# A change to a kernel

A Trainium2 kernel in raw Bass. Each change is traced through the code before it is run; then its result is given, and at the end why.

## The inputs

From the reference program:

~~~python
kernel_name = 'mk_conv_preact_d4_conv_nhwc128_r2_9071e2'
~~~

The reference program's inputs, by name, type and shape:

~~~text
x: float32 [16, 48, 48, 64]
L0_conv_Wf: float32 [64, 132]
L0_conv_bf: float32 [132]
L0_conv_k0: float32 [3, 3, 1, 64]
L0_conv_k1: float32 [5, 5, 1, 64]
L0_conv_k2: float32 [7, 7, 1, 64]
L0_conv_Wh: float32 [64, 64]
L0_conv_bh: float32 [64]
L0_conv_gamma: float32 [64]
L0_conv_beta: float32 [64]
L0_conv_Wp: float32 [64, 64]
L0_conv_bp: float32 [64]
L1_conv_ln_w: float32 [64]
L1_conv_ln_b: float32 [64]
L1_conv_w1: float32 [512, 64]
L1_conv_w2: float32 [64, 256]
L2_conv_A_kernel: float32 [64, 7, 7]
L2_conv_B_kernel: float32 [64, 7, 7]
L2_conv_gate_A_kernel: float32 [64, 7, 7]
L2_conv_gate_B_kernel: float32 [64, 7, 7]
L2_conv_W_out: float32 [64, 64]
L2_conv_b_out: float32 [64]
L3_conv_kernel: float32 [3, 3, 64, 64]
L3_conv_bias: float32 [64]
L3_conv_offset_w: float32 [3, 3, 64, 18]
L3_conv_offset_b: float32 [18]
~~~

## The kernel

This version passes the check below. Parts that the changes do not touch are left out, as marked.

~~~python
import concourse.bass as bass
from concourse import mybir
from collections import namedtuple
from contextlib import ExitStack
FP32 = mybir.dt.float32
BF16 = mybir.dt.bfloat16
I32 = mybir.dt.int32
U32 = mybir.dt.uint32
ALU = mybir.AluOpType
ACT = mybir.ActivationFunctionType
AX = mybir.AxisListType
B, H, W, C = 16, 48, 48, 64
HW = H * W
PITCH = W + 4
PP = PITCH + W
NR = H // 2
# ... lines 17 to 37 left out
NI = 4
NGRP = B // NI
# ... lines 40 to 48 left out
        self.eng, self.sem, self.base, self.n = eng, sem, 0, 0
    def start(self, base):
        self.base, self.n = base, 0
# ... lines 52 to 69 left out
class Tensors:
    def __init__(self, nc, ctx, ins, out):
        def sb(name, shape, dt=FP32):
            return ctx.enter_context(nc.sbuf_tensor(name, shape, dt))
# ... lines 74 to 81 left out
        self.x2 = nc.dram_tensor("x2_all", (B, HW, C), FP32).ap()
# ... lines 83 to 112 left out
def phase_prep(nc, T):
    I = T.ins
    with ExitStack() as ctx:
        def sb(name, shape, dt=FP32):
            return ctx.enter_context(nc.sbuf_tensor(name, shape, dt))
        S = sems(nc, ctx, "p_load p_taps p_const p_dve p_pe p_zero p_pad p_toep p_iota")
# ... lines 119 to 148 left out
        ps = ctx.enter_context(nc.psum_tensor("ps", [128, 512], FP32))
# ... lines 150 to 332 left out
class GroupNorm:
    USES = 4 * NI
    def __init__(self, nc, ctx, T):
        def sb(name, shape):
            return ctx.enter_context(nc.sbuf_tensor("gn_" + name, shape, FP32))
# ... lines 338 to 345 left out
        self.S = sems(nc, ctx, "gn_squared gn_reduced gn_summed gn_var gn_std")
    def use(self, G, stage, m):
        return G * self.USES + stage * NI + m
    def of(self, P, offset, m):
        return P.G * self.USES + 2 * NI + 2 * P.first + offset + m
    def act_square(self, act, xs, sq, i):
        upto(act, self.S.gn_reduced, i)
        self.nc.scalar.activation(sq, xs, ACT.Square).then_inc(self.S.gn_squared, 1)
    def act_std(self, act, np_, i):
        act.wait_ge(self.S.gn_var, i + 1)
        self.nc.scalar.activation(self.rs[0:np_, :], self.m2[0:np_, :], ACT.Sqrt).then_inc(self.S.gn_std, 1)
    def pe_sum(self, pe, ps, np_, i):
        pe.wait_ge(self.S.gn_reduced, i + 1)
        ones = self.T.onesp if np_ == PP else self.T.onesg
        return self.nc.tensor.matmul(ps[0:np_, :], ones[0:np_, 0:np_], self.red[0:np_, :], start=True, stop=True).then_inc(self.S.gn_summed, 1)
# ... lines 361 to 363 left out
    def dve_sums(self, dve, np_, xs, sq, i):
        v = self.nc.vector
        v.tensor_reduce(self.red[0:np_, 0:C], xs.rearrange("p j c -> p c j"), AX.X, ALU.add)
        dve.wait_ge(self.S.gn_squared, i + 1)
        v.tensor_reduce(self.red[0:np_, C:2 * C], sq.rearrange("p j c -> p c j"), AX.X, ALU.add).then_inc(self.S.gn_reduced, 1)
    def dve_var(self, dve, link, ps, np_, i):
        v = self.nc.vector
        dve.wait_ge(self.S.gn_summed, i + 1)
        ms, m2 = self.ms[0:np_, :], self.m2[0:np_, :]
        link(v.tensor_reduce(ms, ps[0:np_, :].rearrange("p (g t) -> p g t", t=2), AX.X, ALU.add))
        mean, sqm = self.ms[0:np_, 0:NG], self.ms[0:np_, NG:C]
        link(v.tensor_tensor(m2, mean, mean, ALU.mult))
        link(v.scalar_tensor_tensor(m2, m2, -1.0, sqm, ALU.mult, ALU.add))
        v.tensor_scalar(m2, m2, 0.0, 1e-5, ALU.max, ALU.add).then_inc(self.S.gn_var, 1)
    def dve_scale(self, dve, link, np_, i, kept=None):
# ... lines 379 to 383 left out
        a, d = (self.a[0:np_, :], self.d[0:np_, :]) if kept is None else (kept[:, 0, :], kept[:, 1, :])
        v.tensor_copy(a.rearrange("p (g t) -> p g t", t=2), bc(rs, g2, 2))
        link(v.scalar_tensor_tensor(d.rearrange("p (g t) -> p g t", t=2), bc(self.ms[0:np_, 0:NG], g2, 2), -1.0,
                                    bc(rs, g2, 2), ALU.mult, ALU.mult))
    def rows(self, ap, np_, tiles):
        return bc(ap[0:np_, :], [np_, tiles, C], 1)
def pair_dma(nc, eng, tile, dram, n, sem, load):
    for h, part in enumerate(halves(tile)):
        side = dram[bass.ds(n, 1), h, :, :, :].rearrange("a w r c -> (a w) r c")
        with nc.allow_non_contiguous_dma(reason="256-byte rows"):
            eng.dma_start(part, side).then_inc(sem, 16) if load else eng.dma_start(side, part).then_inc(sem, 16)
def bank(t, np_, shape):
    n = 1
    for k in shape:
        n *= k
    names = " ".join("abc"[:len(shape)])
    sizes = dict(zip("abc", shape))
    return t[0:np_, 0:n].rearrange(f"p ({names}) -> p {names}", **sizes)
def split_mm(nc, ps, lhs, rhs, start=True, stop=True):
    m = lhs.shape[1]
    nc.tensor.matmul(ps[0:64], lhs[:, 0:64], rhs, start=start, stop=stop)
    return nc.tensor.matmul(ps[64:m], lhs[:, 64:m], rhs, start=start, stop=stop)
def split_mm_32(nc, ps, lhs, rhs):
    for m in range(0, lhs.shape[1], 32):
        last = nc.tensor.matmul(ps[m:m + 32], lhs[:, m:m + 32], rhs, start=True, stop=True)
    return last
def conv_mms(nc, ps, lhs_of, rhs_of, reach):
    for k, off in enumerate(range(-reach, reach + 1)):
        last = nc.tensor.matmul(ps, lhs_of(off), rhs_of(off), start=(k == 0), stop=(off == reach))
    return last
class Stages:
    COUNT = 6
    def __init__(self, nc, ctx):
        self.sem = sems(nc, ctx, "stage").stage
    def enter(self, eng, G, i):
        upto(eng, self.sem, 4 * (G * self.COUNT + i))
# ... lines 420 to 441 stand in the diff
        S = self.S
        pair_dma(self.nc, sp, self.xs[:, m % 2, :, :], self.xd, G * NI + m, (S.a_x_in0, S.a_x_in1)[m % 2], True)
    def first(self, sp, G):
        S = self.S
        for u in range(2):
            sp.dma_start(self.xs[W:PITCH, u, :, :].rearrange("p r c -> p (r c)"), self.T.zgap[:, 0:NR * C]).then_inc((S.a_x_in0, S.a_x_in1)[u], 16)
        self.load(sp, G, 0)
        self.load(sp, G, 1)
    def sp(self, sp, G, k, copied):
        nc, T, S = self.nc, self.T, self.S
        k, p = divmod(k, 3)
        if p:
            return
        q_out = (S.a_q_out0, S.a_q_out1)
        def store(m):
            sp.wait_ge(S.a_q_free, 16 * G + 4 * m + 4)
            pair_dma(nc, sp, self.qs[:, m % 2, :, :], self.qd, G * NI + m, q_out[m % 2], False)
        if k == 0:
            self.st.enter(sp, G, 0)
            if G == 0:
                self.first(sp, 0)
        if 1 <= k <= 2:
            sp.wait_ge(S.a_used, NI * G + k)
            self.load(sp, G, k + 1)
        if G == 0 and k < 4:
            n, c = C // 4, C // 4 * k
            sp.dma_start(T.zlw[c:c + n, :, :], apv(T.zl0, c * ZL0, [[ZL0, n], [0, W], [1, ZL0]])).then_inc(copied[k], 16)
        if k >= 2:
            store(k - 2)
        if k == 3:
            self.after.first(sp, G)
        if k == 5:
# ... lines 474 to 489 stand in the diff
            for g in range(6):
                act.wait_ge(S.a_xt_full, 24 * G + 6 * m + g + 1)
                ps = self.pst[g % 2]
# ... lines 493 to 499 stand in the diff
        if 1 <= k <= NI and p:
            if m >= 2 and p == 1:
                act.wait_ge(q_out[m % 2], 64 * G + 32)
            for g in (0, 1) if p == 1 else (2, 3):
                act.wait_ge(S.a_q_full, 16 * G + 4 * m + g + 1)
                dst = T.R[:, C:C + 4, m, R0 + 6 * g:R0 + 6 * g + 6].rearrange("p c r -> p r c")
                nc.scalar.activation(dst, self.psq[:, :, C:C + 4], ACT.Copy)
                nc.scalar.activation(self.qs[:, m % 2, 6 * g:6 * g + 6, :], self.psq[:, :, 0:C], ACT.Copy).then_inc(S.a_q_free, 1)
                if g % 2 == 0:
                    between()
        if k == NI and p == 2:
            act.wait_ge(S.a_q_free, 16 * (G + 1))
            self.st.leave(act)
    def pe(self, pe, G, k):
        nc, T, S, gn = self.nc, self.T, self.S, self.gn
        k, p = divmod(k, 3)
        m = k - 1
        if k == 0 and p == 0:
            self.st.enter(pe, G, 0)
        if 1 <= k <= NI and p == 0:
            pe.wait_ge(S.a_xn, NI * G + m + 1)
            for g in range(6):
                upto(pe, S.a_xt_free, 24 * G + 6 * m + g - 1)
# ... lines 523 to 529 stand in the diff
                pe.wait_ge(S.a_xt_free, 24 * G + 6 * m + -(-(6 * g + 6) // 4))
                upto(pe, S.a_q_free, 16 * G + 4 * m + g)
                for i in range(6):
                    last = split_mm(nc, self.psq[:, i, :], self.xt[:, 6 * g + i, :], T.wf[:, 0:C + 4])
                last.then_inc(S.a_q_full, 1)
                if g < 3:
                    pe.wait_ge(S.a_xt_free, 24 * G + 6 * m + 2 * g + 2)
                    upto(pe, S.a_c_free, 12 * G + 3 * m + g)
                    for i in range(8):
                        last = split_mm(nc, self.psc[:, i, :], self.xt[:, 8 * g + i, :], T.wf[:, C + 4:2 * C + 4])
                    last.then_inc(S.a_c_full, 1)
        if k == NI and p == 2:
            pe.wait_ge(S.a_q_full, 16 * (G + 1))
# ... lines 543 to 549 stand in the diff
        if k == 0 and p == 0:
            self.st.enter(dve, G, 0)
# ... lines 552 to 560 stand in the diff
        if 1 <= k <= NI and p:
            for g in (0, 1) if p == 1 else (2,):
                dve.wait_ge(S.a_c_full, 12 * G + 3 * m + g + 1)
                dst = T.R[:, 0:C, m, R0 + 8 * g:R0 + 8 * g + 8].rearrange("p c r -> p r c")
                v.tensor_copy(dst, self.psc).then_inc(S.a_c_free, 1)
        if k < NI and p == 2:
            gn.dve_scale(dve, link, PP, i)
            xu = self.xn[:, k % 2, :, 0:C]
            v.tensor_tensor(xu, self.xs[:, k % 2, :, :], gn.rows(gn.a, PP, NR), ALU.mult).then_inc(S.a_used, 1)
            dve.wait_ge(S.a_used, NI * G + k + 1)
            v.tensor_tensor(xu, xu, gn.rows(gn.d, PP, NR), ALU.add).then_inc(S.a_xn, 1)
        if k == NI and p == 2:
            dve.wait_ge(S.a_c_free, 12 * (G + 1))
            self.st.leave(dve)
class StageB:
    STEPS = [8] * 19
    def __init__(self, nc, ctx, tmp, T, st, pb):
        def sb(name, shape, dt=FP32):
            return tmp.enter_context(nc.sbuf_tensor("b_" + name, shape, dt))
        self.nc, self.T, self.st = nc, T, st
        self.S = sems(nc, ctx, "b_t00 b_t01 b_t10 b_t11 b_t20 b_t21 b_gap b_zero b_zlw0 b_zlw1 b_zlw2 b_zlw3 b_halo b_c0 b_c1 b_c2 b_g0 b_g1 b_g2 b_acc b_mean b_ctx b_gt")
        S = self.S
        self.t_in = ((S.b_t00, S.b_t01), (S.b_t10, S.b_t11), (S.b_t20, S.b_t21))
        self.copied = (S.b_zlw0, S.b_zlw1, S.b_zlw2, S.b_zlw3)
        self.full, self.done = (S.b_c0, S.b_c1, S.b_c2), (S.b_g0, S.b_g1, S.b_g2)
        self.b1 = sb("x1", [PP, 4, 16, NR + 4])
        self.b2 = sb("x2", [PP, 3, 16, NR + 4])
        self.b3 = sb("x3", [PP, 2, 16, NR])
        self.tmp = sb("tmp", [PP, 4, NI, NR])
        self.csum = sb("csum", [PP, C, NI])
        sb("hole", [PP, 6144])
        self.tt = sb("tt", [PP, 2, OB[2] + 4 * LB[2]])
        self.ps = [bank(pb[l], PP, (16, NR)) for l in range(3)]
        self.psg = bank(pb[0], C, (NI,))
    def load(self, sp, l, q):
        T = self.T
        n = KS0[l] * PITCH
# ... lines 598 to 622 left out
    def sp(self, sp, G, k):
        S = self.S
# ... lines 625 to 631 left out
        if k == 16:
            self.after.first(sp, G)
# ... lines 634 to 636 left out
        nc, T, S = self.nc, self.T, self.S
# ... lines 638 to 670 left out
        nc, T, S = self.nc, self.T, self.S
# ... lines 672 to 696 left out
        nc, T, S, v = self.nc, self.T, self.S, self.nc.vector
# ... lines 698 to 723 left out
class StageC:
    STEPS = [2, 8, 8, 4] + [8, 9, 12, 8] * (NI - 1) + [8, 9, 7, 6] + [8, 2, 7, 1]
    def __init__(self, nc, ctx, tmp, T, st, gn, pb):
        def sb(name, shape, dt=FP32):
            return tmp.enter_context(nc.sbuf_tensor("c_" + name, shape, dt))
        self.nc, self.T, self.st, self.gn = nc, T, st, gn
        self.S = sems(nc, ctx, "c_x_in0 c_x_in1 c_q_in0 c_q_in1 c_t_full c_t_free c_gw c_gwr c_m_full c_m_free c_xo c_sq c_var c_std c_aug c_x1 c_out0 c_out1")
        self.ct = sb("ct", [C + 2, NR, PP])
        self.sq = sb("sq", [PP, NR, C])
# ... lines 733 to 736 left out
        sb("hole", [PP, 464])
        self.xs = sb("xs", [PP, 2, NR, C])
# ... lines 739 to 741 left out
        self.pst = [bank(pb[k], C + 2, (4, PP)) for k in range(2)]
        self.psm = [bank(pb[2 + k], PP, (8, C)) for k in range(2)]
        self.psw = pb[4]
        self.psn = pb[4][:, 2 * C:4 * C]
# ... lines 746 to 750 left out
        base = 0 if k == 0 else per + 2 * per * (k - 1)
        return base if second or k == 0 else base + per
    def load_q(self, sp, G, m):
        S = self.S
        pair_dma(self.nc, sp, self.qs[:, m % 2, :, :], self.qd, G * NI + m, (S.c_q_in0, S.c_q_in1)[m % 2], True)
    def load_x(self, sp, G, m):
        S = self.S
        pair_dma(self.nc, sp, self.xs[:, m % 2, :, :], self.xd, G * NI + m, (S.c_x_in0, S.c_x_in1)[m % 2], True)
    def first(self, sp, G):
        S = self.S
        for u in range(2):
            for t, sem in ((self.qs, (S.c_q_in0, S.c_q_in1)), (self.xs, (S.c_x_in0, S.c_x_in1))):
# ... lines 763 to 766 left out
    def sp(self, sp, G, k):
        nc, S = self.nc, self.S
# ... lines 769 to 777 left out
        if k >= 2:
            m = k - 2
            sp.wait_ge(S.c_x1, NI * G + m + 1)
            pair_dma(nc, sp, self.xs[:, m % 2, :, :], self.od, G * NI + m, out[m % 2], False)
            if m < 2:
                sp.wait_ge(out[m % 2], 64 * G + 32)
                sp.wait_ge(self.gn.S.gn_reduced, self.gn.use(G, 1, m) + 1)
                self.load_x(sp, G, m + 2)
        if k == 3:
            self.after.load(sp, G, 0)
        if k == 4:
            self.after.load(sp, G, 1)
        if k == 5:
            for u in range(2):
                sp.wait_ge(out[u], 64 * (G + 1))
            self.after.load(sp, G, 2)
            self.st.leave(sp)
    def pe(self, pe, G, k):
        nc, T, S, gn = self.nc, self.T, self.S, self.gn
# ... lines 797 to 809 left out
        if k >= 2 and p == 0:
            gn.pe_sum_wide(pe, self.psn, gn.use(G, 1, k - 2))
        if k < NI and p == 1:
            upto(pe, S.c_gwr, NI * G + k)
            if k >= 2:
                pe.wait_ge(gn.S.gn_var, gn.use(G, 1, k - 2) + 1)
# ... lines 816 to 839 left out
    def act(self, act, G, k, between):
        nc, T, S, gn = self.nc, self.T, self.S, self.gn
# ... lines 842 to 861 left out
        if k < NI and p == 2:
            act.wait_ge(S.c_xo, NI * G + k + 1)
            nc.scalar.activation(self.sq[:, :, :], self.xo[:, u, :, 0:C], ACT.Square).then_inc(S.c_sq, 1)
# ... lines 865 to 867 left out
        if 1 <= k <= NI and p == 3:
            act.wait_ge(S.c_x1, NI * G + k)
            gn.act_square(act, self.xs[:, (k - 1) % 2, :, :], self.sq[:, :, :], gn.use(G, 1, k - 1))
        if k >= 2 and p == 0:
            gn.act_std(act, 128, gn.use(G, 1, k - 2))
        if k == NI and p == 1:
            self.after.square_h(act, G, 0)
        if k == NI and p == 2:
            self.after.std_h(act, G, 0)
        if k == NI + 1 and p == 0:
            self.after.layer_norm(act, G, 0)
# ... lines 879 to 881 left out
    def dve(self, dve, link, G, k):
        nc, T, S, gn, v = self.nc, self.T, self.S, self.gn, self.nc.vector
        x_in, q_in = (S.c_x_in0, S.c_x_in1), (S.c_q_in0, S.c_q_in1)
# ... lines 885 to 887 left out
        if 1 <= k <= NI and p == 2:
            m, m2 = k - 1, self.turns(k, True, 3)
            u = m % 2
            dve.wait_ge(x_in[u], 80 * G + 16 + 32 * (m // 2 + 1))
            if m:
                dve.wait_ge(gn.S.gn_reduced, gn.use(G, 1, m - 1) + 1)
            for g in range(3):
                dve.wait_ge(S.c_m_full, 24 * G + m2 + g + 1)
                v.tensor_tensor(self.sq[:, 8 * g:8 * g + 8, :], self.psm[(m2 + g) % 2],
                                bc(self.rs[:, u, 8 * g:8 * g + 8], [PP, 8, C], 2), ALU.mult).then_inc(S.c_m_free, 1)
            dve.wait_ge(S.c_m_free, 24 * G + m2 + 3)
            v.tensor_tensor(self.xs[:, u, :, :], self.xs[:, u, :, :], self.sq[:, :, :], ALU.add).then_inc(S.c_x1, 1)
# ... lines 900 to 902 left out
        if k < NI and p == 2:
# ... lines 904 to 914 left out
            link(v.tensor_reduce(s2, self.sq[:, :, :], AX.X, ALU.add))
# ... lines 916 to 921 left out
        if 1 <= k <= NI and p == 3:
            gn.dve_sums(dve, PP, self.xs[:, (k - 1) % 2, :, :], self.sq[:, :, :], gn.use(G, 1, k - 1))
        if k >= 2 and p == 0:
            gn.dve_var(dve, link, self.psn, 128, gn.use(G, 1, k - 2))
        if k >= 2 and p == 1:
            gn.dve_scale(dve, link, 128, gn.use(G, 1, k - 2), T.norm1[:, k - 2, :, :])
        if k == NI and p == 1:
            self.after.normalise(dve, link, G, 0)
        if k == NI and p == 3:
            self.after.rstd_h(dve, link, G, 0)
        if k == NI + 1 and p == 2:
            self.after.h_scaled(dve, link, G, 0)
        if k == NI + 1 and p == 3:
            self.st.leave(dve)
class StageL:
    HEAD = 2
    PER = 7
    STEPS = [6, 8] + [14, 7, 10, 10, 10, 9, 8] * (NI - 1) + [14, 8, 6, 10, 10, 8, 12] + [1]
    F = 4 * C
    def __init__(self, nc, ctx, tmp, T, st, gn, pb):
        def sb(name, shape, dt=FP32):
            return tmp.enter_context(nc.sbuf_tensor("l_" + name, shape, dt))
        F = self.F
        self.nc, self.T, self.st, self.gn = nc, T, st, gn
        self.S = sems(nc, ctx, "l_in0 l_in1 l_in2 l_xn l_sqh l_var l_std l_rstd l_ln l_hq l_tr_free l_tr_full l_ab_full l_relu l_fs l_gs l_g "
                               "l_gq l_o_full l_o_free l_x2 l_out0 l_out1")
        S = self.S
# ... lines 949 to 964 left out
        self.xs = sb("xs", [128, 3, J, C])
        T.norm1 = sb("norm1", [128, NI, 2, C])
        self.ptr = [pb[k][:, :].bitcast(BF16)[:, 0:768].rearrange("p (a b) -> p a b", a=6) for k in range(2)]
        self.pab = [bank(pb[k], 128, (2, F)) for k in range(4)]
        self.pso = bank(pb[4], 128, (6, C))
        self.lin = (S.l_in0, S.l_in1, S.l_in2)
        self.sd, self.od = (t.rearrange("b (j p) c -> b p j c", p=128) for t in (T.x1, T.x2))
    def load(self, sp, G, m):
        with self.nc.allow_non_contiguous_dma(reason="256-byte rows"):
            src = self.sd[bass.ds(G * NI + m, 1), :, :, :].rearrange("a p j c -> (a p) j c")
            sp.dma_start(self.xs[:, m % 3, :, :], src).then_inc(self.lin[m % 3], 16)
    def loaded(self, eng, G, m):
        eng.wait_ge(self.lin[m % 3], 16 * (NI // 3 * (m // 3) + 1) + 16 * (2 if m % 3 == 0 else 1) * G)
    def sp(self, sp, G, k):
        nc, T, S = self.nc, self.T, self.S
# ... lines 980 to 983 left out
        if k >= self.HEAD + self.PER and p == 2 or m == NI:
            m -= 1
            sp.wait_ge(S.l_x2, NI * G + m + 1)
            with nc.allow_non_contiguous_dma(reason="256-byte rows"):
                sp.dma_start(self.od[bass.ds(G * NI + m, 1), :, :, :].rearrange("a p j c -> (a p) j c"), self.xs[:, m % 3, :, :]).then_inc(out[m % 2], 16)
# ... lines 989 to 991 left out
        if k == len(self.STEPS) - 2:
            sp.wait_ge(S.l_gq, 2 * NI * (G + 1))
            self.after.patches(sp, G * NI, 0)
            sp.wait_ge(out[0], 32 * (G + 1))
            sp.wait_ge(out[1], 32 * G + 16)
            self.after.load_x(sp, G * NI + 1, 1)
        if k == len(self.STEPS) - 1:
# ... lines 999 to 1002 left out
        nc, T, S, gn = self.nc, self.T, self.S, self.gn
# ... lines 1004 to 1065 left out
        nc, S = self.nc, self.S
# ... lines 1067 to 1069 left out
        nc, S = self.nc, self.S
# ... lines 1071 to 1073 left out
        nc, S = self.nc, self.S
# ... lines 1075 to 1078 left out
    def normalise(self, dve, link, G, m):
        nc, T, S, gn, v = self.nc, self.T, self.S, self.gn, self.nc.vector
        xn, shape = self.xn[:, :, :], [128, J, C]
        self.loaded(dve, G, m)
        link(v.tensor_tensor(xn, self.xs[:, m % 3, :, :], gn.rows(T.norm1[:, m, 0, :], 128, J), ALU.mult))
# ... lines 1084 to 1093 left out
        nc, T, S, gn, v = self.nc, self.T, self.S, self.gn, self.nc.vector
# ... lines 1095 to 1099 left out
        nc, T, S, gn, v = self.nc, self.T, self.S, self.gn, self.nc.vector
# ... lines 1101 to 1109 left out
        nc, T, S, gn = self.nc, self.T, self.S, self.gn
# ... lines 1111 to 1177 left out
    def dve(self, dve, link, G, k):
        nc, T, S, gn, v = self.nc, self.T, self.S, self.gn, self.nc.vector
# ... lines 1180 to 1209 left out
        def result(m, q):
# ... lines 1211 to 1215 left out
            xs = self.xs[:, m % 3, :, :]
            v.tensor_tensor(xs, xs, self.ot[:, :, :], ALU.add).then_inc(S.l_x2, 1)
# ... lines 1218 to 1251 left out
class StageD:
# ... lines 1253 to 1256 left out
    def __init__(self, nc, ctx, tmp, T, st, gn, pb):
        def sb(name, shape, dt=FP32):
            return tmp.enter_context(nc.sbuf_tensor("d_" + name, shape, dt))
        self.nc, self.T, self.st, self.gn = nc, T, st, gn
        self.S = sems(nc, ctx, "n_in0 n_in1 n_done n_out d_wd0 d_wd1 d_kept d_x0 d_x1 d_conv d_c d_e d_bt d_ga d_gc d_abs d_exp d_sp d_h d_at d_e2 d_zz")
        S = self.S
        self.x_in, self.p_in = (S.n_in0, S.n_in1), (S.d_x0, S.d_x1)
# ... lines 1264 to 1268 left out
        self.xs = [t[:, :, :] for t in (xs0, xs1)]
        self.xo = sb("xo", [NH, HC, 4, C])
        self.c1 = self.px[0:C, 0, 0, 0:6, :].rearrange("p b c -> p (b c)")
        self.sq, self.eg = T.spare, T.gate
        self.ab = T.spare.rearrange("p j c -> p (j c)").rearrange("p (c k) -> p c k", c=C)
        self.psx = [t.rearrange("p (c k) -> p c k", k=64) for t in (pb[0][0:NPAT, :], pb[1][0:NPAT, :])]
        self.pga = pb[2][0:WIN, 0:256].rearrange("p (c k) -> p c k", k=4)
        self.pgt = pb[2][0:C, 256:256 + 4 * WIN].rearrange("p (a b k) -> p a b k", a=2, b=2)
        self.psn = pb[4][:, 6 * C:8 * C]
    def load_x(self, sp, i, m):
        xs, d, sem = self.xs[m % 2], self.T.x2[i], self.x_in[m % 2]
        row = list(xs.ap[0])[0]
        for h, w0, n, x in ((0, 3, NR + 3, 0), (0, 0, 3, W - 3), (1, 0, NR + 3, NR - 3), (1, NR + 3, 3, 0)):
            dst = apv(xs, h * row + w0 * C, [[2 * row, H], [1, n * C]])
            sp.dma_start(dst, apv(d, x * C, [[W * C, H], [1, n * C]])).then_inc(sem, 16)
    def patches(self, sp, i, m):
        S = self.S
# ... lines 1286 to 1293 left out
        nc, T, S = self.nc, self.T, self.S
# ... lines 1295 to 1348 left out
    def pe(self, pe, P, k):
        nc, T, S, gn = self.nc, self.T, self.S, self.gn
# ... lines 1351 to 1365 left out
        if k < 2 and p == 0:
            gn.pe_sum(pe, self.psn, NH, gn.of(P, 0, k))
        if 0 <= m < P.n:
# ... lines 1369 to 1372 left out
            if k < P.n and p == 2:
                gn.pe_sum(pe, self.psn, NH, gn.of(P, 0, k))
# ... lines 1375 to 1395 left out
    def act(self, act, P, k, between):
        nc, T, S, gn = self.nc, self.T, self.S, self.gn
        k, p = divmod(k, 4)
        m, n = k - 2, k - 1
        def square():
            act.wait_ge(self.x_in[k % 2], 64 * (P.base // 2 + k // 2 + 1))
            if m >= 1:
                act.wait_ge(S.d_h, P.base + m)
            gn.act_square(act, self.xs[k % 2][:, 3:NR + 3, :], self.sq, gn.of(P, 0, k))
# ... lines 1405 to 1411 left out
        if k < 2 and p == 0:
            square()
        if not 0 <= m < P.n:
            between()
        if k < 2 and p == 0:
            gn.act_std(act, NH, gn.of(P, 0, k))
        if 0 <= m < P.n:
# ... lines 1419 to 1421 left out
            if p == 0 and k < P.n:
                square()
            if p == 2 and k < P.n:
                gn.act_std(act, NH, gn.of(P, 0, k))
# ... lines 1426 to 1453 left out
    def dve(self, dve, link, P, k):
        nc, T, S, gn, v = self.nc, self.T, self.S, self.gn, self.nc.vector
        k, p = divmod(k, 4)
        m = k - 2
        xs = self.xs[k % 2]
        def sums():
            dve.wait_ge(self.x_in[k % 2], 64 * (P.base // 2 + k // 2 + 1))
            gn.dve_sums(dve, NH, xs[:, 3:NR + 3, :], self.sq, gn.of(P, 0, k))
        def normalise():
            i = gn.of(P, 0, k)
            gn.dve_scale(dve, link, NH, i)
            link(v.tensor_tensor(xs, xs, gn.rows(gn.a, NH, NR + 6), ALU.mult))
            upto(dve, S.n_out, 224 * (P.base + k))
            src = apv(xs, 0, [list(xs.ap[0]), [C, HC], [PC * C, 4], [1, C]])
# ... lines 1468 to 1472 left out
        if k < 2 and p == 0:
            sums()
            gn.dve_var(dve, link, self.psn, NH, gn.of(P, 0, k))
            normalise()
        if 0 <= m < P.n:
            for c in (2 * p, 2 * p + 1):
                turn = 8 * (P.base + m) + c
                dve.wait_ge(S.d_e, turn + 1)
                v.tensor_tensor(T.H[:, P.first + m, 8 * c:8 * c + 8, :], self.psx[c % 2][:, :, NPOS:2 * NPOS], self.eg[:, c % 2, :, :], ALU.mult)\
                    .then_inc(S.d_bt, 1)
                if c == 0 and m >= 1:
                    self.final(dve, P, m - 1)
                if c == 3 and k < P.n:
                    sums()
                if c == 5 and k < P.n:
                    gn.dve_var(dve, link, self.psn, NH, gn.of(P, 0, k))
            if k < P.n and p == 3:
                normalise()
        if m == P.n and p == 0:
            self.final(dve, P, P.n - 1)
        if k == P.n + 2 and p == 0:
            dve.wait_ge(S.d_gc, P.base + P.turn + P.n + 1)
            ap = bc(T.apatch[:, :, :, :, :].rearrange("c a r b w -> c (a r b w)"), [C, P.n, 96], 1)
            c1, zz = self.c1[:, 0:96 * P.n], T.zz[:, 96 * P.first:96 * (P.first + P.n)]
            z4 = zz.rearrange("c (m k) -> c m k", m=P.n)
            v.tensor_tensor(z4, z4, ap, ALU.mult).then_inc(S.d_at, 1)
            dve.wait_ge(S.d_e2, P.turn + 1)
            link(v.tensor_scalar(c1, zz, -1.0, 1.0, ALU.mult, ALU.add))
            link(v.scalar_tensor_tensor(zz, c1, 1.0, zz, ALU.add, ALU.mult))
            link(v.tensor_tensor(c1, c1, c1, ALU.mult))
            link(v.scalar_tensor_tensor(zz, c1, 1.0, zz, ALU.add, ALU.mult))
            link(v.tensor_tensor(c1, c1, c1, ALU.mult))
            link(v.scalar_tensor_tensor(zz, c1, 1.0, zz, ALU.add, ALU.mult))
            v.tensor_scalar(zz, zz, 256.0 / 255.0, None, ALU.mult).then_inc(S.d_zz, 1)
            dve.wait_ge(S.d_zz, P.turn + 1)
            self.st.leave(dve)
    def final(self, dve, P, m):
        T, S, v = self.T, self.S, self.nc.vector
        i = P.base + m
        dve.wait_ge(S.d_sp, i + 1)
        h = T.H[:, P.first + m, :, :]
        v.scalar_tensor_tensor(h, h, 0.0, self.ab, ALU.max, ALU.add).then_inc(S.d_h, 1)
        dve.wait_ge(S.d_h, i + 1)
# ... lines 1516 to 1522 stand in the diff
        self.nc, self.T, self.st, self.gn = nc, T, st, gn
        self.S = sems(nc, ctx, "f_in0 f_in1 f_pad f_one f_ta_full f_ta_free f_zz f_m_full f_m_free f_y_full f_y_free f_x3 f_xn f_dup f_off f_o_free "
                               "f_idx f_cw f_x3_out f_edge f_table f_i_out")
        S = self.S
        self.x_in = (S.f_in0, S.f_in1)
        self.xs = sb("xs", [NH, 2, NR, C])
        self.sq = sb("sq", [NH, NR, C])
        self.xn = sb("xn", [NH, NR, 2, C])
        self.ht = sb("ht", [C + 2, HW])
        self.xall = sb("xall", [128, 2, 2 * XW])
        self.xlr = [self.xall[:, u, 0:XW] for u in range(2)]
        self.xc = [self.xall[0:C + 1, u, XW:2 * XW] for u in range(2)]
        self.ys = sb("ys", [128, 3, J, 18])
        self.pos = sb("pos", [128, J, KK, 2])
        self.fl = sb("fl", [128, J, KK, 2])
        self.wf = sb("wf", [128, J, KK, 2])
        self.idf = sb("idf", [128, J, KK])
        self.idx = sb("idx", [128, J * KK], U32)
        self.cw = sb("cw", [128, J, KK, 4])
        self.pth = [pb[k][0:C, 0:3 * NPAT].rearrange("p (i a b) -> p i a b", i=3, a=BR) for k in range(2)]
        self.pta = [bank(pb[k], 128, (4, NH)) for k in range(2)]
        self.pm = bank(pb[2], NH, (8, C))
        self.py = bank(pb[3], 128, (J // 2, 54))
        self.po = bank(pb[4], 128, (J, KK, 2))
        self.psn = pb[4][:, J * KK * 2:J * KK * 2 + 2 * C]
        self.tab = [t.rearrange("(y x) k -> y x k", y=H + 1) for t in T.table]
    @staticmethod
    def table_of(P, k):
        return k // 3 if k % 3 == 2 and k // 3 < P.n else None
    @staticmethod
    def placed(P, k):
        return k // 3 - 2 if k % 3 == 2 and 2 <= k // 3 < P.n + 2 else None
    @staticmethod
    def turn_h(j):
        return 0 if j == 0 else 14 * j - 6
    @staticmethod
    def turn_x(P, m):
        return 14 * m + 16 if m < P.n - 1 else 14 * m + 8
    def sp(self, sp, P, k):
        nc, T, S = self.nc, self.T, self.S
# ... lines 1563 to 1565 left out
        def load(m):
            sp.dma_start(self.xs[:, m % 2, :, :], side(T.x2, m)).then_inc(self.x_in[m % 2], 16)
        def table(m):
            xn = self.xn[:, :, 0, :]
            row = list(xn.ap[0])
            for dy in range(2):
                for dx in range(2):
                    for h in range(2):
                        dst = self.tab[P.base + m][1 - dy:1 - dy + H, 1 - dx + NR * h:1 - dx + NR * h + NR, (2 * dy + dx) * C:(2 * dy + dx + 1) * C]
                        src = apv(xn, h * row[0], [[2 * row[0], H], [2 * C, NR], [1, C]])
                        with nc.allow_non_contiguous_dma(reason="256-byte rows"):
                            sp.dma_start(dst, src).then_inc(S.f_table, 16)
        def edges(m):
            t = self.tab[P.base + m].rearrange("y x (k c) -> y x k c", k=4)
            with nc.allow_non_contiguous_dma(reason="borders"):
                for y, k0 in ((0, 0), (H, 2)):
                    sp.dma_start(t[y, :, k0:k0 + 2, :].rearrange("x k c -> x (k c)"), apv(T.zgap, 0, [[2 * C, W + 1], [1, 2 * C]])).then_inc(S.f_edge, 16)
                for k4 in range(4):
                    y, x = (1 if k4 < 2 else 0), (0 if k4 % 2 == 0 else W)
                    sp.dma_start(t[y:y + H, x, k4, :], apv(T.zgap, 0, [[C, H], [1, C]])).then_inc(S.f_edge, 16)
        if k == 0:
            self.st.enter(sp, P.G, P.stage + 1)
            load(0)
            load(1)
            for u in range(2):
                sp.dma_start(self.xall[:, u, :], T.xpad).then_inc(S.f_pad, 16)
        if k == 1:
            for m in range(P.n):
                edges(m)
        if p == 2 and j < P.n:
            sp.wait_ge(S.f_x3, P.base + j + 1)
            sp.dma_start(side(T.x3, j), self.xs[:, j % 2, :, :]).then_inc(S.f_x3_out, 16)
            sp.wait_ge(S.f_xn, P.base + j + 1)
            table(j)
            if j + 2 < P.n:
                sp.wait_ge(S.f_x3_out, 16 * (P.base + j + 1))
                load(j + 2)
        if p == 2 and 2 <= j < P.n + 2:
            m = j - 2
            n = P.base + m
            sp.wait_ge(S.f_idx, P.base + m + 1)
# ... lines 1607 to 1613 stand in the diff
            sp.wait_ge(S.f_table, 128 * (P.base + P.n))
            sp.wait_ge(S.f_edge, 96 * (P.base + P.n))
            sp.wait_ge(S.f_i_out, 32 * (P.base + P.n))
            self.st.leave(sp)
    def pe(self, pe, P, k):
        nc, T, S, gn = self.nc, self.T, self.S, self.gn
        ident = T.ident[0:NH, 0:NH]
        j, p = divmod(k, 3)
        a, b, c = j, j - 1, j - 2
        def h_turn(m, g):
            upto(pe, S.f_ta_free, 14 * P.base + self.turn_h(m) + g - 1)
            for i in range(3):
                last = nc.tensor.transpose(self.pth[g % 2][:, i, :, :].rearrange("p a b -> p (a b)"), T.H[:, P.first + m, :, 3 * g + i], ident)
            last.then_inc(S.f_ta_full, 1)
        def x_turn(g):
            if g == 0:
                pe.wait_ge(S.f_dup, P.base + b + 1)
                pe.wait_ge(S.f_pad, 32 * (P.turn + 1))
            upto(pe, S.f_ta_free, 14 * P.base + self.turn_x(P, b) + g - 1)
            for i in range(4):
                last = nc.tensor.transpose(self.pta[g % 2][:, i, :], self.xn[:, 4 * g + i, :, :].rearrange("p a c -> p (a c)"), ident)
            last.then_inc(S.f_ta_full, 1)
        def out_turn(g):
            if g == 0:
                pe.wait_ge(S.f_zz, P.base + a + 1)
            upto(pe, S.f_m_free, 3 * (P.base + a) + g)
            hv = self.ht[:, :].rearrange("c (p j) -> c j p", j=NR)
            for i in range(8):
                last = split_mm_32(nc, self.pm[:, i, :], hv[:, 8 * g + i, :], T.wo[:, :])
            last.then_inc(S.f_m_full, 1)
        def taps(half, n0, n1):
            if n0 == 0:
                if half == 0:
                    pe.wait_ge(S.f_ta_free, 14 * P.base + self.turn_x(P, c) + 6)
                upto(pe, S.f_y_free, 2 * (P.base + c) + half)
            for t in range(n0, n1):
                t0 = PAD + 128 * (J // 2 * half + t)
# ... lines 1651 to 1655 left out
        def combine():
            pe.wait_ge(S.f_y_free, 2 * (P.base + c) + 2)
            upto(pe, S.f_o_free, P.base + c)
# ... lines 1659 to 1662 left out
            last.then_inc(S.f_off, 1)
        if k == 0:
            self.st.enter(pe, P.G, P.stage + 1)
            pe.wait_ge(S.f_one, P.turn + 1)
        new, mid, old = a < P.n, 0 <= b < P.n, 0 <= c < P.n
        if k == 0:
            for g in range(8):
                h_turn(0, g)
        if p == 0:
            if old:
                taps(0, 0, 9)
            if mid:
                x_turn(0)
                x_turn(1)
        if p == 1:
            if new:
                out_turn(0)
            if mid:
                x_turn(2)
            if old:
                taps(1, 0, 4)
            if new:
                out_turn(1)
            if mid:
                x_turn(3)
            if old:
                taps(1, 4, 9)
            if new:
                out_turn(2)
            if mid:
                x_turn(4)
                x_turn(5)
        if p == 2:
            if old:
                combine()
            if new:
                gn.pe_sum(pe, self.psn, NH, gn.of(P, P.n, a))
# ... lines 1700 to 1705 stand in the diff
    def act(self, act, P, k, between):
        nc, T, S, gn = self.nc, self.T, self.S, self.gn
        j, p = divmod(k, 3)
        a, b, c = j, j - 1, j - 2
        def taps(half):
            act.wait_ge(S.f_y_full, 2 * (P.base + c) + half + 1)
            upto(act, S.f_off, P.base + c)
            dst = self.ys[:, :, J // 2 * half:J // 2 * half + J // 2, :].rearrange("p d t k -> p t d k")
            nc.scalar.activation(dst, self.py.rearrange("p t (d k) -> p t d k", d=3), ACT.Copy).then_inc(S.f_y_free, 1)
        def moves(g):
            if g == 0:
                if b < 2:
                    act.wait_ge(S.f_pad, 32 * (P.turn + 1))
                else:
                    act.wait_ge(S.f_y_full, 2 * (P.base + b - 1))
            act.wait_ge(S.f_ta_full, 14 * P.base + self.turn_x(P, b) + g + 1)
            def move(p0, shift, j0, j1, q0, qs):
                t = (self.xlr if shift else self.xc)[b % 2][p0:p0 + C, :]
                n = (NH - q0 + qs - 1) // qs
                dst = apv(t, PAD + shift + 4 * g + j0 + NR * q0, [list(t.ap[0]), [1, j1 - j0], [NR * qs, n]])
                return nc.scalar.activation(dst, self.pta[g % 2][p0:p0 + C, j0:j1, q0:NH:qs], ACT.Copy)
            move(0, 0, 0, 4, 0, 1)
            if g < 5:
                move(0, 1, 0, 4, 0, 1)
            else:
                move(0, 1, 0, 3, 0, 1)
                move(0, 1, 3, 4, 0, 2)
            if g:
                last = move(C, -1, 0, 4, 0, 1)
            else:
                move(C, -1, 1, 4, 0, 1)
                last = move(C, -1, 0, 1, 1, 2)
            last.then_inc(S.f_ta_free, 1)
        def h_moves(m):
            if m:
                act.wait_ge(S.f_m_full, 3 * (P.base + m))
            for g in range(8):
# ... lines 1743 to 1747 left out
        if k == 0:
            self.st.enter(act, P.G, P.stage + 1)
        new, mid, old = a < P.n, 0 <= b < P.n, 0 <= c < P.n
        if k == 0:
            h_moves(0)
        if p == 0:
            if new:
                between()
            if old:
                taps(0)
                if not new:
                    between()
            if mid:
                moves(0)
                moves(1)
        if p == 1:
            if not mid and new:
                between()
            if mid:
                moves(2)
                between()
                moves(3)
            if old:
                taps(1)
                if not mid:
                    between()
            if new:
                act.wait_ge(S.f_x3, P.base + a + 1)
                gn.act_square(act, self.xs[:, a % 2, :, :], self.sq[:, :, :], gn.of(P, P.n, a))
            if mid:
                moves(4)
                moves(5)
        if p == 2 or k == 3 * P.n + 6:
            between()
        if p == 2 and new:
            gn.act_std(act, NH, gn.of(P, P.n, a))
            if a + 1 < P.n:
# ... lines 1785 to 1790 stand in the diff
    def dve(self, dve, link, P, k):
        nc, T, S, gn, v = self.nc, self.T, self.S, self.gn, self.nc.vector
        j, p = divmod(k, 3)
        xs = self.xs[:, j % 2, :, :]
        if k == 0:
            self.st.enter(dve, P.G, P.stage + 1)
            v.memset(self.ht[C:C + 2, :], 1.0).then_inc(S.f_one, 1)
        if k == 0:
            self.corners(dve, P, 0)
        if p == 1 and j < P.n:
            dve.wait_ge(self.x_in[j % 2], 16 * (P.base // 2 + j // 2 + 1))
            for g in range(3):
                dve.wait_ge(S.f_m_full, 3 * (P.base + j) + g + 1)
                v.tensor_tensor(xs[:, 8 * g:8 * g + 8, :], xs[:, 8 * g:8 * g + 8, :], self.pm, ALU.add).then_inc(S.f_m_free, 1)
            dve.wait_ge(S.f_m_free, 3 * (P.base + j) + 3)
            dve.sem_inc(S.f_x3, 1)
            gn.dve_sums(dve, NH, xs, self.sq[:, :, :], gn.of(P, P.n, j))
        if p == 2 and j < P.n:
            i = gn.of(P, P.n, j)
            gn.dve_var(dve, link, self.psn, NH, i)
            gn.dve_scale(dve, link, NH, i)
            upto(dve, S.f_table, 128 * (P.base + j))
            if j:
                dve.wait_ge(S.f_ta_full, 14 * P.base + self.turn_x(P, j - 1) + 6)
            xn = self.xn[:, :, 0, :]
            link(v.tensor_tensor(xn, xs, gn.rows(gn.a, NH, NR), ALU.mult))
            v.tensor_tensor(xn, xn, gn.rows(gn.d, NH, NR), ALU.add).then_inc(S.f_xn, 1)
            dve.wait_ge(S.f_xn, P.base + j + 1)
            if j + 1 < P.n:
# ... lines 1820 to 1825 stand in the diff
        T, S, v = self.T, self.S, self.nc.vector
        dve.wait_ge(S.f_ta_free, 14 * P.base + self.turn_h(m) + 8)
        hd, zz = self.ht[0:C, :], T.zz[:, 96 * (P.first + m):96 * (P.first + m) + 96].rearrange("c (a r b w) -> c a r b w", a=2, r=PR, b=2)
        for a in range(2):
            at = apv(hd, a * (H - PR) * W, [list(hd.ap[0]), [W, PR], [W - PC, 2], [1, PC]])
            last = v.tensor_tensor(at, at, zz[:, a, :, :, :], ALU.mult)
        last.then_inc(S.f_zz, 1)
    def places(self, dve, link, P, m):
        nc, T, S, v = self.nc, self.T, self.S, self.nc.vector
        MAGIC = 1.5 * 2.0 ** 23
        dve.wait_ge(S.f_off, P.base + m + 1)
        upto(dve, S.f_i_out, 32 * (P.base + m))
        pos, fl, wf, wm = (a[:, :, :, :] for a in (self.pos, self.fl, self.wf, self.pos))
        idf = self.idf[:, :, :]
        v.tensor_tensor(pos, self.po, T.grid[:, :, :, :], ALU.add).then_inc(S.f_o_free, 1)
        dve.wait_ge(S.f_o_free, P.base + m + 1)
        link(v.tensor_scalar(pos, pos, -1.0, float(H), ALU.max, ALU.min))
        link(v.tensor_scalar(fl, pos, MAGIC, MAGIC, ALU.add, ALU.subtract))
        link(v.tensor_tensor(wf, fl, pos, ALU.is_gt))
        link(v.tensor_tensor(fl, fl, wf, ALU.subtract))
        link(v.tensor_scalar(fl, fl, float(H - 1), None, ALU.min))
        link(v.tensor_tensor(wf, pos, fl, ALU.subtract))
        link(v.tensor_scalar(wm, wf, -1.0, 1.0, ALU.mult, ALU.add))
        link(v.scalar_tensor_tensor(idf, fl[:, :, :, 0], float(W + 1), fl[:, :, :, 1], ALU.mult, ALU.add))
        link(v.tensor_scalar(idf, idf, float(W + 2), None, ALU.add))
        v.tensor_copy(self.idx[:, :], idf.rearrange("p j k -> p (j k)")).then_inc(S.f_idx, 1)
        for c, (a, b) in enumerate(((wm, wm), (wm, wf), (wf, wm), (wf, wf))):
            last = v.tensor_tensor(self.cw[:, :, :, c], a[:, :, :, 0], b[:, :, :, 1], ALU.mult)
        last.then_inc(S.f_cw, 1)
        dve.wait_ge(S.f_cw, P.base + m + 1)
class Deform:
    TILES = B * J
    PARTS = ((0, 4), (4, KK))
    NB = 2
    def __init__(self, nc, ctx, T, pv, pw, pc):
        def sb(name, shape, dt=FP32):
            return ctx.enter_context(nc.sbuf_tensor("e_" + name, shape, dt))
        self.nc, self.T = nc, T
        self.S = sems(nc, ctx, "e_i_in0 e_i_in1 e_xr_in0 e_xr_in1 e_cw e_g0a e_g0b e_g1a e_g1b e_vw e_add e_v_full e_v_free e_o_full e_res e_out e_one")
        S = self.S
# ... lines 1866 to 1883 left out
        nc, T, S, f = self.nc, self.T, self.S, F.S
# ... lines 1885 to 1899 left out
        nc, S = self.nc, self.S
# ... lines 1901 to 1904 left out
        nc, T, S = self.nc, self.T, self.S
# ... lines 1906 to 1919 left out
        nc, T, S = self.nc, self.T, self.S
# ... lines 1921 to 1930 left out
        nc, T, S = self.nc, self.T, self.S
# ... lines 1932 to 1944 left out
        nc, S = self.nc, self.S
# ... lines 1946 to 1952 left out
        nc, S, v = self.nc, self.S, self.nc.vector
# ... lines 1954 to 1977 left out
        S, v = self.S, self.nc.vector
# ... lines 1979 to 1989 left out
    for G, group in enumerate(sizes):
# ... lines 1991 to 1996 left out
PARTS = parts_of([(NI,)] * (NGRP - 1) + [(2, 2)])
def sequence():
    order = []
    for G, group in enumerate(PARTS):
        for s, kind in enumerate((StageA, StageB, StageC, StageL)):
            for k, w in enumerate(kind.STEPS):
# ... lines 2003 to 2005 left out
        for c, P in enumerate(group):
# ... lines 2007 to 2015 left out
    for s, P, k, w in steps:
# ... lines 2017 to 2056 left out
    for s, P, k, w in steps:
# ... lines 2058 to 2075 left out
def body(nc, T):
    with ExitStack() as ctx:
        pb = [ctx.enter_context(nc.psum_tensor(f"e_p{n}", [128, 512], FP32)) for n in ("v", "w", "c")]
        E = Deform(nc, ctx, T, *pb)
        gn = GroupNorm(nc, ctx, T)
# ... lines 2081 to 2094 left out
        for n, stage in enumerate(stages):
            stage.after = stages[(n + 1) % len(stages)]
# ... lines 2097 to 2167 left out
~~~

## The check

Each version is built for the chip and then run in the instruction-level simulator with its race detector on. The run must end, and the outputs must be finite and agree with the reference within bounds. A version can fail by a data race, a semaphore race, a deadlock, NaN or inf, wrong values, a read of memory that it has not written, or a refusal by the build. The simulator fills memory that was never written with NaN and refuses most reads of bytes that still belong to an earlier tile.

## Change 1, to the kernel above

~~~diff
--- before.py
+++ after.py
@@ -420,22 +420,22 @@
     def leave(self, eng):
         eng.sem_inc(self.sem, 1)
 class StageA:
-    STEPS = [12, 4, 4] + [12, 8, 7] * (NI - 1) + [8, 6, 6] + [1, 1, 1]
+    STEPS = [4, 4, 4] + [12, 8, 7] * (NI - 1) + [8, 6, 6] + [1, 1, 1]
     def __init__(self, nc, ctx, tmp, T, st, gn, pb):
         def sb(name, shape, dt=FP32):
             return tmp.enter_context(nc.sbuf_tensor("a_" + name, shape, dt))
         self.nc, self.T, self.st, self.gn = nc, T, st, gn
         self.S = sems(nc, ctx, "a_x_in0 a_x_in1 a_used a_xn a_xt_full a_xt_free a_q_full a_c_full a_q_free a_c_free a_q_out0 a_q_out1")
-        self.sq = sb("sq", [PP, NR, C])
         self.xn = sb("xn", [PP, 2, NR, C + 1])
         self.xt = sb("xt", [C + 1, NR, PP])
         self.qs = sb("qs", [PP, 2, NR, C])
-        sb("hole", [PP, 12400])
+        sb("hole", [PP, 13936])
         self.xs = sb("xs", [PP, 2, NR, C])
+        self.sq = sb("sq", [PP, NR, C])
         self.pst = [bank(pb[k], C + 1, (4, PP)) for k in range(2)]
         self.psq = bank(pb[2], PP, (6, C + 4))
         self.psc = bank(pb[3], PP, (8, C))
-        self.psn = pb[4][:, 0:2 * C]
+        self.psn = pb[4][:, 6 * C:8 * C]
         self.xd = T.ins["x"].rearrange("b (r h) w c -> b h w r c", h=2)
         self.qd = T.q.rearrange("b (r h w) c -> b h w r c", h=2, w=W)
     def load(self, sp, G, m):
@@ -474,16 +474,22 @@
             for u in range(2):
                 sp.wait_ge(q_out[u], 64 * (G + 1))
             self.st.leave(sp)
+    def square(self, act, G, m):
+        act.wait_ge((self.S.a_x_in0, self.S.a_x_in1)[m % 2], 80 * G + 16 + 32 * (m // 2 + 1))
+        self.gn.act_square(act, self.xs[:, m % 2, :, :], self.sq[:, :, :], self.gn.use(G, 0, m))
+    def sums(self, dve, G, m):
+        dve.wait_ge((self.S.a_x_in0, self.S.a_x_in1)[m % 2], 80 * G + 16 + 32 * (m // 2 + 1))
+        self.gn.dve_sums(dve, PP, self.xs[:, m % 2, :, :], self.sq[:, :, :], self.gn.use(G, 0, m))
     def act(self, act, G, k, between):
         nc, T, S, gn = self.nc, self.T, self.S, self.gn
-        x_in, q_out = (S.a_x_in0, S.a_x_in1), (S.a_q_out0, S.a_q_out1)
+        q_out = (S.a_q_out0, S.a_q_out1)
         k, p = divmod(k, 3)
         m = k - 1
         if k == 0 and p == 0:
             self.st.enter(act, G, 0)
         if k < NI and p == 0:
-            act.wait_ge(x_in[k % 2], 80 * G + 16 + 32 * (k // 2 + 1))
-            gn.act_square(act, self.xs[:, k % 2, :, :], self.sq[:, :, :], gn.use(G, 0, k))
+            if k or G == 0:
+                self.square(act, G, k)
             if k == 0:
                 between()
         if 1 <= k <= NI and p == 0:
@@ -493,7 +499,7 @@
                 nc.scalar.activation(self.xt[:, 4 * g:4 * g + 4, :], ps, ACT.Copy).then_inc(S.a_xt_free, 1)
                 if g == 0:
                     between()
-        if k < NI and p == 1:
+        if k < NI and p == 1 and (k or G == 0):
             gn.act_std(act, PP, gn.use(G, 0, k))
         if k > NI or (k == 0 and p):
             between()
@@ -523,7 +529,7 @@
                 for i in range(4):
                     last = nc.tensor.transpose(self.pst[g % 2][:, i, :], self.xn[:, m % 2, 4 * g + i, :], T.ident[0:PP, 0:PP])
                 last.then_inc(S.a_xt_full, 1)
-        if k < NI and p == 0:
+        if k < NI and p == 0 and (k or G == 0):
             gn.pe_sum(pe, self.psn, PP, gn.use(G, 0, k))
         if 1 <= k <= NI and p:
             for g in (0, 1) if p == 1 else (2, 3):
@@ -543,7 +549,6 @@
             self.st.leave(pe)
     def dve(self, dve, link, G, k):
         nc, T, S, gn, v = self.nc, self.T, self.S, self.gn, self.nc.vector
-        x_in = (S.a_x_in0, S.a_x_in1)
         k, p = divmod(k, 3)
         m = k - 1
         i = gn.use(G, 0, min(k, NI - 1))
@@ -552,9 +557,8 @@
             v.memset(self.xn[:, :, :, C:C + 1], 1.0)
             v.memset(T.R[:, 0:C, :, 0:R0], 0.0)
             v.memset(T.R[:, 0:C, :, R0 + NR:R0 + NR + 2], 0.0)
-        if k < NI and p == 0:
-            dve.wait_ge(x_in[k % 2], 80 * G + 16 + 32 * (k // 2 + 1))
-            gn.dve_sums(dve, PP, self.xs[:, k % 2, :, :], self.sq[:, :, :], i)
+        if k < NI and p == 0 and (k or G == 0):
+            self.sums(dve, G, k)
             gn.dve_var(dve, link, self.psn, PP, i)
         if k == 1 and p == 0:
             self.after.zeros(dve, G)
@@ -1516,7 +1520,7 @@
 class StageF:
     @staticmethod
     def steps(n):
-        return [10, 14, 6] + [16, 22, 6] + [22, 26, 6] * (n - 2) + [16, 20, 6] + [12, 10, 8] + [1]
+        return [10, 14, 6] + [16, 22, 6] + [22, 26, 6] * (n - 2) + [16, 20, 6] + [12, 14, 10] + [1]
     def __init__(self, nc, ctx, tmp, T, st, gn, pb):
         def sb(name, shape, dt=FP32):
             return tmp.enter_context(nc.sbuf_tensor("f_" + name, shape, dt))
@@ -1607,7 +1611,7 @@
             sp.dma_start(T.idx[bass.ds(n, 1), :, :].rearrange("a p k -> (a p) k"), self.idx[:, :]).then_inc(S.f_i_out, 16)
             sp.wait_ge(S.f_cw, P.base + m + 1)
             sp.dma_start(T.cw[bass.ds(n, 1), :, :].rearrange("a p k -> (a p) k"), self.cw[:, :, :, :].rearrange("p j k c -> p (j k c)")).then_inc(S.f_i_out, 16)
-        if k == 3 * P.n + 3 and P.G + 1 < NGRP:
+        if k == 3 * P.n + 1 and P.G + 1 < NGRP:
             self.after.first(sp, P.G + 1)
         if k == 3 * P.n + 6:
             sp.wait_ge(S.f_x3_out, 16 * (P.base + P.n))
@@ -1700,6 +1704,9 @@
             if a + 1 < P.n:
                 for g in range(8):
                     h_turn(a + 1, g)
+        if k == 3 * P.n + 6 and P.G + 1 < NGRP:
+            pe.wait_ge(S.f_o_free, P.base + P.n)
+            gn.pe_sum(pe, self.after.psn, PP, gn.use(P.G + 1, 0, 0))
         if k == 3 * P.n + 6:
             pe.wait_ge(S.f_off, (P.base + P.n))
             self.st.leave(pe)
@@ -1785,6 +1792,10 @@
                 h_moves(a + 1)
             act.wait_ge(S.f_xn, P.base + a + 1)
             nc.scalar.activation(self.xn[:, :, 1, :], self.xn[:, :, 0, :], ACT.Copy).then_inc(S.f_dup, 1)
+        if k == 3 * P.n + 4 and P.G + 1 < NGRP:
+            self.after.square(act, P.G + 1, 0)
+        if k == 3 * P.n + 6 and P.G + 1 < NGRP:
+            gn.act_std(act, PP, gn.use(P.G + 1, 0, 0))
         if k == 3 * P.n + 6:
             act.wait_ge(S.f_y_free, 2 * (P.base + P.n))
             self.st.leave(act)
@@ -1820,6 +1831,10 @@
                 self.corners(dve, P, j + 1)
         if p == 2 and 2 <= j < P.n + 2:
             self.places(dve, link, P, j - 2)
+        if k == 3 * P.n + 4 and P.G + 1 < NGRP:
+            self.after.sums(dve, P.G + 1, 0)
+        if k == 3 * P.n + 6 and P.G + 1 < NGRP:
+            gn.dve_var(dve, link, self.after.psn, PP, gn.use(P.G + 1, 0, 0))
         if k == 3 * P.n + 6:
             self.st.leave(dve)
     def corners(self, dve, P, m):
~~~

### Trace

1. The diff, hunk by hunk.
 - StageA `STEPS[0]` goes 12 to 4.
 - `a_sq` moves from the front of the A buffers to behind `a_xs`, and the hole goes 12400 to 13936 floats. `psn` moves in `pb[4]` from columns 0:128 to 384:512.
 - New `square` and `sums` hold the old `a_x_in` waits. A's act calls `square` and `act_std` for k = 0 only when G is 0.
 - A's pe and dve do the same for `pe_sum`, `dve_sums` and `dve_var`.
 - StageF `steps` weights change at k = 3n+4 and 3n+5.
 - F's sp issues `after.first` at 3n+1 instead of 3n+3.
 - F's pe gains a `f_o_free` wait and `pe_sum` at 3n+6.
 - F's act gains `square` at 3n+4 and `act_std` at 3n+6.
 - F's dve gains `sums` at 3n+4 and `dve_var` at 3n+6.

2. A's addresses, relative to the stage base, in bytes per partition (PITCH 52, PP 100, NR 24).
 - Before: sq 6144, xn 2·24·65·4 = 12480, xt 24·100·4 = 9600, qs 12288, hole 49600. So xs starts at 90112 and ends at 102400.
 - After: 12480 + 9600 + 12288 = 34368, and hole 55744 puts xs at 90112 again. sq takes 102400 to 108544. The hole grew by exactly 6144.

3. Does F still use bytes of A.xs or A.sq when A's work is pulled in? F's size depends on XW, defined in left-out lines. F's last buffer is `cw`. It is written by `places` at k = 17 (n = 4, m = 3), later than the old `first` at k = 15. Were `cw` above 90112, the passing version would already have had an unordered overlap with the xs load. So F ends at or below 90112, and both A.xs and A.sq are clear of it. The move to k = 13 meets no F buffer either.

4. Is D finished with those bytes? F's sp, act and dve all run `self.st.enter(..., P.stage + 1)` at k = 0, waiting for four leaves per earlier stage. The loads at 13 and the sq write at 16 come after.

5. Does B's early work in A hit the new sq or the shifted xn/xt/qs? B's x1, x2, x3, tmp and csum end at 18176, and tt starts at 42752. The old A used 0 to 40512 apart from the hole. The new low region, 0 to 34368, lies inside it, so nothing pulled in that avoided the old buffers can hit the new ones. For sq at 102400, an early write to contiguous tt would have to cross A.xs, still live at A k = 3. The bodies of B `first` and `zeros` are left out, so a write only above 102400 is not excluded by a printed line, though a contiguous gap fill would cross xs.

6. Load semaphore, group G+1. `first` adds 16 for the gap rows and 32 for image 0 to `a_x_in0`; each group totals 16 + 2·32 = 80. `square(act, G+1, 0)` waits for 80(G+1)+16+32, which is exactly everything issued so far on it (48 above the old total). No partial sum of two unordered DMAs can meet it. `sums` makes the same wait on DVE, so the removed dve wait in A at k = 0 is replaced earlier on the same engine. Gap partitions 48 to 51 are covered by the 16.

7. GroupNorm numbering. F's last use is `gn.of(P, P.n, 3)` = 16G+8+4+3 = 16G+15. The new one is `use(G+1,0,0)` = 16G+16. act_square needs `gn_reduced` ≥ 16G+16, reached by the sums at k = 10. The numbers are consecutive on every engine, and A's k = 1 continues with 16G+17. The condition `P.G + 1 < NGRP` covers groups 0 to 2, each with the single part (4,). Group 3, with two parts, adds nothing, and A at G = 0 keeps its own statistics. No use is doubled or missed.

8. Are the shared gn buffers free?
 - `red`: rewritten by `sums` at 16; pe_sum 15 had finished, since dve_var at 11 waited for `gn_summed`.
 - `ms`, `m2`: rewritten at 18; the last readers were the linked dve_scale at 11 and act_std 15, whose `gn_std` precedes dve_scale's result. The opening of dve_scale is left out, but A's own k = 1 uses the same order.
 - `rs`: written by act_std after `gn_var` 16G+17, behind the earlier scale.
 - Nothing else runs gn_ work before A's `dve_scale` at k = 0, p = 2, with `i = gn.use(G,0,0)`. So `ms` and `rs` survive.

9. PSUM bank 4. F's `po` is columns 0:324 and F's psn is 324:452; A's psn at 384:512 overlaps F's psn. DVE's last read of F's psn is dve_var at 11. Its last read of po is the first add of `places` at 17, raising `f_o_free` to base+4. pe waits for `f_o_free` ≥ P.base+P.n = base+4 before the matmul. The skill's PSUM page says that two engines on one bank and quadrant collide even at disjoint columns; this wait separates them. After that, DVE touches the bank only in dve_var, behind `gn_summed`. The matmul is `start=True`, which clears bits for the bank, but no accumulation there is open, since `combine` finished earlier. Output is 100 partitions by 128 columns, inside one bank.

10. Can the pulled-in pieces deadlock?
 - Step 16: act's `taps(1)` waits for pe taps of the same step, then square waits for the sp loads of step 13. dve's sums waits for `gn_squared`.
 - Step 18: pe waits for dve steps 16 and 17; dve_var waits for pe; act does `between()`, then act_std waits for `gn_var`.
 - The chain is act16, dve16, pe18, dve18, act18, without a cycle. `between()` is still called in A at k = 0, p = 0, and p = 1, 2 through `(k == 0 and p)`.

11. Does leaving F with work pending matter? `sem_inc` for leave may pass an unfinished engine instruction. The pending ones are pe_sum (bank 4, gn_red), dve_var's last op and act_std (gn buffers). No A instruction reuses those before pe_sum of k = 1, which waits for `gn_reduced`. A.xn overlies F.xs, whose outgoing DMAs sp waits for.

12. A.xs reload: `load(2)` waits for `a_used`, raised by DVE after dve_scale, which depends on `gn_squared` through sums. So act's early read is over. A.sq at k = 1 is guarded by `gn_reduced`. The memsets at A k = 0 keep their place ahead of `a_xn` on the DVE queue.

13. Space: A's extent grows by 6144 to 108544. The other stages and the persistent buffers are partly left out, so no total can be formed. The weights steer the interleaving with Deform in left-out lines. Totals shift by −8 per A and +6 per F, and whether anything asserts on them is not printed.

14. Weighing. No fault follows from the printed lines. The riskiest new access is the matmul into `pb[4]` while F's offsets are being read; `pe.wait_ge(S.f_o_free, P.base + P.n)` closes it. What remains is space and the hidden schedule. The forecast is that the version should pass.

Verdict before the run: it passes the check (chance of passing: 85 in 100).

### Result

The version passed the check.

## Why change 1 passed

A near version failed with a data race:

~~~text
PsumBankConflict: PSUM bank conflict (core 0): PE WRITE(a_p4) and the earlier DVE READ(f_p4) both use PSUM bank 7, partitions 0-31, and nothing orders them: the earlier instruction is DVE instruction #865 and engine PE is only synchronized with DVE instructions through #864.
Prior Instruction I-47226 : DVE TensorTensor wait:S[f_i_out]>=96 out=[dt.float32@f_pos_set:[[324, 128], [1, 324]]] in=[dt.float32@f_p4_set:[[512, 128], [1, 324]], dt.float32@grid_set:[[324, 128], [1, 324]]] op=AluOpType.add  update:S[f_o_free]++1
[cut]
~~~

From that version to this one:

~~~diff
--- before.py
+++ after.py
@@ -1705,5 +1705,6 @@
                 for g in range(8):
                     h_turn(a + 1, g)
-        if k == 3 * P.n + 5 and P.G + 1 < NGRP:
+        if k == 3 * P.n + 6 and P.G + 1 < NGRP:
+            pe.wait_ge(S.f_o_free, P.base + P.n)
             gn.pe_sum(pe, self.after.psn, PP, gn.use(P.G + 1, 0, 0))
         if k == 3 * P.n + 6:
@@ -1833,5 +1834,5 @@
         if k == 3 * P.n + 4 and P.G + 1 < NGRP:
             self.after.sums(dve, P.G + 1, 0)
-        if k == 3 * P.n + 5 and P.G + 1 < NGRP:
+        if k == 3 * P.n + 6 and P.G + 1 < NGRP:
             gn.dve_var(dve, link, self.after.psn, PP, gn.use(P.G + 1, 0, 0))
         if k == 3 * P.n + 6:
~~~

The place most easily broken is `pb[4]`. `self.after.psn` is now columns 384:512 of the bank whose columns 0:324 hold F's `po`. In `places`, the DVE reads it in `v.tensor_tensor(pos, self.po, ...)`, which raises `f_o_free`.

The near version issued `pe_sum` at `k == 3 * P.n + 5` with no wait on that counter. For n = 4 that is k = 17, the step in which `places` handles image 3. The message names exactly this pair: a PE write to `a_p4`, and the DVE TensorTensor that waits for `f_i_out` >= 96 (32·3) and reads 324 columns of `f_p4`. PE was ordered only through DVE #864, and the read is #865.

The columns are disjoint, but the checker's message orders by bank and partitions. The skill's PSUM page gives the same rule for the chip: two engines in one bank and quadrant collide whatever the columns.

This version closes it with `pe.wait_ge(S.f_o_free, P.base + P.n)` before the matmul. In group 0 that demands 4, the increment of that last read. The move to `3 * P.n + 6` alone would order nothing between engines; that form was not run. DVE's next read of the bank, in `dve_var`, waits for `gn_summed`.

The trace in hindsight. The forecast was right. Step 9 decided it: it found `po` at 0:324 beside the new psn at 384:512, dated the last read to `places` at 17, and named the `f_o_free` wait, which is the pair in the near version's message.

Step 11 is false where it says "No A instruction reuses those before pe_sum of k=1". A's `dve_scale` at k = 0, p = 2 reads `ms`, and A's `dve_sums` for k = 1 rewrites `red` before that matmul can run. The rewrite is safe because `dve_var` had already waited for `gn_summed`.

Step 5 rested partly on left-out bodies, step 8 on the hidden start of `dve_scale`, and step 13 left space and the schedule open. The pass settles these for the build and simulator.

To carry over. When a matmul of the next stage is pulled into the tail of the current one, list every other engine's last access to that PSUM bank, at any column, and require a wait that covers this access, such as one on the semaphore that it itself raises.
